# A change to a kernel

A Trainium2 kernel in raw Bass. Each change is traced through the code before it is run; then its result is given, and at the end why.

## The inputs

From the reference program:

~~~python
kernel_name = 'mk_xattn_ffn_d2_seqx_r8_0dfbd4'
~~~

The reference program's inputs, by name, type and shape:

~~~text
x: float32 [4, 256, 256]
ctx_2048: float32 [4, 256, 256]
L0_ffn_router_w: float32 [32, 256]
L0_ffn_router_b: float32 [32]
L0_ffn_gate_w: float32 [32, 192, 256]
L0_ffn_up_w: float32 [32, 192, 256]
L0_ffn_down_w: float32 [32, 256, 192]
L0_ffn_shared_gate_w: float32 [192, 256]
L0_ffn_shared_up_w: float32 [192, 256]
L0_ffn_shared_down_w: float32 [256, 192]
L1_xattn_gamma: float32 []
L1_ffn_gate_w: float32 [8, 256]
L1_ffn_w1: float32 [8, 176, 256]
L1_ffn_w2: float32 [8, 176, 256]
L1_ffn_w3: float32 [8, 256, 176]
L1_ffn_sw1: float32 [352, 256]
L1_ffn_sw2: float32 [352, 256]
L1_ffn_sw3: float32 [256, 352]
~~~

## The kernel

This version passes the check below. Parts that the changes do not touch are left out, as marked.

~~~python
from contextlib import ExitStack
import numpy as np
import concourse.bass as bass
from concourse import mybir
ALU = mybir.AluOpType
ACT = mybir.ActivationFunctionType
AX = mybir.AxisListType
F32 = mybir.dt.float32
F16 = mybir.dt.float16
BF16 = mybir.dt.bfloat16
I32 = mybir.dt.int32
U32 = mybir.dt.uint32
P = 128
LN_EPS = 1e-5
FP8_MAX = 448.0
ACT_EPS = 1e-4
W_EPS = 1e-6
ROUTED_SCALE = 1.8
UNROLL = 8
BUFS = 4
EARLY = 9
HEAD = 32
class Moe:
    def __init__(self, name, E, K, half, shared, n_tok):
        self.name, self.E, self.K, self.J, self.S = name, E, K, half, shared
        most = (n_tok * K + (P - 1) * E) // P
        self.tiles = -(-most // UNROLL) * UNROLL
        self.gu = 2 * 2 * 2 * half
def mk_xattn_ffn(nc, x, ctx, ctxT, router_w0, router_b0, w_gu0, w_dn0, gamma, router_w1, w_gu1, w_dn1, out):
    NT, _, H = x.shape
    C = H // P
    n_tok = NT * P
    NB = ctx.shape[0]
    HPT = P // HEAD
    SCALE = float(HEAD) ** -0.5
# ... lines 36 to 39 left out
    with ExitStack() as es:
        def sb(name, shape, dt=F32):
            return es.enter_context(nc.sbuf_tensor(name, shape, dt))
        def sem(name):
            return es.enter_context(nc.semaphore(name))
        bank = [es.enter_context(nc.psum_tensor(f"bank{i}", [P, 512], F32)) for i in range(8)]
        W_COLS = (L0.S + L0.E) * L0.stride
        arena = sb("arena", [P, W_COLS])
        x_sb = sb("x_sb", [P, NT, H])
        xn = sb("xn", [P, NT, H])
        ident = sb("ident", [P, P])
        ident16 = sb("ident16", [P, P], BF16)
# ... lines 52 to 71 left out
        st = sb("st", [P, NT, 6])
        mv = sb("mv", [P, NT, 2])
        ve = sb("ve", [P, NT])
        nt = sb("nt", [P, NT])
        rstd = sb("rstd", [P, NT])
        amc = sb("amc", [P, 16])
        amx = sb("amx", [P, 16])
# ... lines 79 to 85 left out
        def routed(name, shape_of, dt=F32, rows=P):
            flat = sb(name, [rows, max(int(np.prod(shape_of(L))) for L in (L0, L1))], dt)
            for L in (L0, L1):
                shape = shape_of(L)
                v = flat[:, 0:int(np.prod(shape))]
                small[L.name][name] = v.rearrange("p (t k) -> p t k", t=shape[0]) if len(shape) == 2 else v
        routed("lg", lambda L: (NT, L.E))
        routed("m16", lambda L: (NT, L.E), BF16)
        for n in ("top", "idxf"):
            routed(n, lambda L: (NT, 8))
        routed("idx", lambda L: (NT, 8), U32)
        for n, dt in (("rw", F32), ("slotf", F32), ("tf", F32), ("pf", F32), ("sloti", I32), ("ti", I32), ("pi", I32),
                      ("back", U32)):
            routed(n, lambda L: (NT, L.K), dt)
# ... lines 100 to 107 left out
        routed("te", lambda L: (L.tiles,), rows=1)
        routed("etab", lambda L: (L.tiles,), I32, rows=1)
        for n in ("nm", "rsum", "rinv"):
            small[n] = sb("att_" + n, [P, 4, 2])
        def part(at, cols):
            return arena[:, at:at + cols], at + cols
        LATE = 6
# ... lines 115 to 121 left out
        wq = wq.bitcast(BF16).rearrange("p (b k n) -> p b k n", b=NB, k=C)
        v_x = xn[:].rearrange("p t h -> p (t h)")
        qx = ysb[:].rearrange("p s h -> p (s h)").bitcast(BF16)
        xqT = xg[:].rearrange("p s h -> p (s h)").bitcast(BF16).rearrange("p (t k m) -> p t k m", t=NT, k=C)
        RS = {}
# ... lines 127 to 144 left out
        w1_all, at = part(at, (L1.S + L1.E) * L1.stride)
        k_sb, at = part(at, NB * C * H)
        vT, at = part(at, NB * C * H)
        k_sb = k_sb.rearrange("p (t n) -> p t n", t=NT)
        vT = vT.rearrange("p (b k n) -> p b k n", b=NB, k=C)
        pr_sb, at = part(at, 4 * 2 * H)
# ... lines 151 to 160 left out
        xn_d = {L.name: nc.dram_tensor(L.name + "_xn", (n_tok, H), F32, kind="Internal").ap() for L in (L0, L1)}
        ys_d = {L.name: nc.dram_tensor(L.name + "_ys", (L.tiles * P, H), F32, kind="Internal").ap() for L in (L0, L1)}
# ... lines 163 to 176 left out
        M = {}
        for L in (L0, L1):
# ... lines 179 to 187 left out
            M[L.name] = m
        x2_ready, q_ready, s_done, nm_ready, p_raw, p_ready, tp_done, pT_ready, av_done, x3_ready = (
            sem(n) for n in ("x2_ready", "q_ready", "s_done", "nm_ready", "p_raw", "p_ready", "tp_done", "pT_ready", "av_done", "x3_ready"))
        rinv_ready, p1_ready = sem("rinv_ready"), sem("p1_ready")
        out_ready, stored = sem("out_ready"), sem("stored")
        block = es.enter_context(nc.Block())
        nheads = NT * HPT
        ALONE = 8
        def turns(eng, L, turn):
            n = L.tiles // UNROLL
            turn(0, 0, True, False)
            with eng.Fori(1, n - 1) as g:
                turn(g * UNROLL, g, False, False)
            turn((n - 1) * UNROLL, n - 1, False, True)
        @block.sync
        def _(sp):
# ... lines 204 to 206 left out
            def experts(L, a, b, w_gu, w_dn, done):
                w = arena[:, a * L.stride:b * L.stride].rearrange("p (e c) -> p e c", c=L.stride)
                sp.dma_start(w[:, :, 0:L.gu], w_gu[:, a:b, :]).then_inc(done, 16)
                sp.dma_start(w[0:L.J, :, L.gu:L.stride], w_dn[:, a:b, :]).then_inc(done, 16)
            def store_xn(L):
                m = M[L.name]
                sp.wait_ge(m["xn_ready"], NT)
                sp.dma_start(xn_d[L.name].rearrange("(t p) h -> p t h", p=P), xn[:]).then_inc(m["xn_stored"], 16)
            def store_tiles(L):
                m = M[L.name]
                def turn(base, group, first, last):
                    for j in range(UNROLL):
                        sp.wait_ge(m["y_copied"], base + j + 1)
                        b = j % BUFS
                        sp.dma_start(ys_d[L.name][bass.ds((base + j) * P, P), :], ysb[:, b, :]).then_inc(m["y_stored"][b], 16)
                turns(sp, L, turn)
                for b in range(BUFS):
                    sp.wait_ge(m["y_stored"][b], 16 * (L.tiles // BUFS))
# ... lines 225 to 234 left out
            for b in range(NB):
                if b == 1:
                    sp.wait_ge(rows_back[1], rows_in["m0"])
                sp.dma_start(k_sb[:, C * b:C * b + C, :], ctx[b].rearrange("(k p) n -> p k n", p=P)).then_inc(k_in[b], 16)
                sp.dma_start(vT[:, b], ctxT[b].rearrange("(k p) n -> p k n", p=P)).then_inc(v_in[b], 16)
            for t in range(NT):
# ... lines 241 to 249 left out
        def _(pool):
            step = [0]
            def link(ins):
                step[0] += 1
                ins.then_inc(pool_step, 1)
                pool.wait_ge(pool_step, step[0])
# ... lines 256 to 267 left out
            for buf, pattern, rows in ((iota16, [[1, P]], 0), (iota_e, [[1, L0.E]], 0), (thr, [[P, NT]], 0),
                                       (tokid, [[P, NT]], 1)):
                nc.gpsimd.iota(buf[:], pattern, base=0, channel_multiplier=rows,
                               allow_small_or_imprecise_dtypes=True).then_inc(consts, 1)
            pool.wait_ge(c_mag, 1)
            link(nc.gpsimd.tensor_tensor(v_c, v_c, c_c, ALU.add))
            nc.gpsimd.tensor_tensor(wq.rearrange("p b k n -> p (b k n)"), v_c, c_c, ALU.subtract).then_inc(wq_ready, 1)
            def shared_pass(L, i):
                q = M[L.name]["pass"][i]
                for t in range(NT + 1):
                    if t < NT:
# ... lines 279 to 281 left out
                        nc.gpsimd.tensor_tensor(hh[:, t % 2, 0:2 * L.J], sg[:, t % 2, 0:2 * L.J], up[:, t % 2, 0:2 * L.J],
                                                ALU.mult).then_inc(q["h_ready"], 1)
                    if t >= 1:
                        pool.wait_ge(q["y_copied"], t)
                        nc.gpsimd.tensor_tensor(x_sb[:, t - 1, :], x_sb[:, t - 1, :], ysb[:, (t - 1) % 2, :],
                                                ALU.add).then_inc(q["added"], 1)
            def gathers(L):
                m, d = M[L.name], small[L.name]
                pool.wait_ge(m["xn_stored"], 16)
                pool.wait_ge(m["table"], 1)
                def turn(base, group, first, last):
                    for j in range(UNROLL):
                        s, b = base + j, j % BUFS
                        if not first or j >= BUFS:
                            pool.wait_ge(m["t_done"], s - BUFS + 1)
                        nc.gpsimd.tensor_copy(gidx[:, b:b + 1], d["tab"][:, bass.ds(s, 1)]).then_inc(m["idx_col"], 1)
                        pool.wait_ge(m["idx_col"], s + 1)
                        pool.sem_inc(m["idx_seen"], 1)
                        nc.gpsimd.indirect_dma_start(
                            out=xg[:, b, :], out_offset=None, in_=xn_d[L.name],
                            in_offset=bass.IndirectOffsetOnAxis(ap=gidx[:, b:b + 1], axis=0)).then_inc(m["xg_in"][b], 16)
                turns(pool, L, turn)
            def gather_back(L):
                m, d = M[L.name], small[L.name]
                for b in range(BUFS):
                    pool.wait_ge(m["y_stored"][b], 16 * (L.tiles // BUFS))
                for t in range(NT):
                    for k in range(L.K):
                        nc.gpsimd.indirect_dma_start(
                            out=back_rows[L.name][:, t, k, :], out_offset=None, in_=ys_d[L.name],
                            in_offset=bass.IndirectOffsetOnAxis(ap=d["back"][:, t, k:k + 1], axis=0)
                        ).then_inc(rows_back[t], 16)
            def head_norm(g):
                pool.wait_ge(rinv_ready, g + 1)
                nc.gpsimd.tensor_scalar(pr_sb[:, g % 4, 1, :], pr_sb[:, g % 4, 1, :], small["rinv"][:, g % 4, 1:2],
                                        None, ALU.mult).then_inc(p1_ready, 1)
            shared_pass(L0, 0)
            gathers(L0)
            gather_back(L0)
            for g in range(ALONE, nheads):
                head_norm(g)
            shared_pass(L1, 0)
# ... lines 324 to 326 left out
        def _(act):
# ... lines 328 to 337 left out
            def router_copies(L):
                m = M[L.name]
                for t in range(NT):
                    act.wait_ge(m["rt_T"], t + 1)
                    nc.scalar.activation(RS[L.name]["xT"][:, t].rearrange("p c m -> p (c m)"), bank[t % 2][:, 0:H],
                                         ACT.Copy).then_inc(m["rt_Tsb"], 1)
# ... lines 344 to 351 left out
                        if alone:
                            ins = nc.scalar.activation(up[:, t % 2, 0:J2], bank[4 + t % 2][:, J2:2 * J2], ACT.Copy)
                        ins.then_inc(q["evacuated"], 1)
                    if t >= 1:
                        act.wait_ge(q["ht_done"], t)
                        if t >= 3:
                            act.wait_ge(q["d_done"], t - 2)
                        nc.scalar.activation(hT[0:L.J, (t - 1) % 2].rearrange("p a m -> p (a m)"), bank[6][0:L.J, 0:2 * P],
                                             ACT.Copy).then_inc(q["hT_copied"], 1)
                        if alone:
                            act.wait_ge(q["d_done"], t)
                            if t >= 3:
                                act.wait_ge(q["added"], t - 2)
                            nc.scalar.activation(ysb[:, (t - 1) % 2, :], bank[7][:, 0:H], ACT.Copy).then_inc(q["y_copied"], 1)
            def tiles(L):
                m = M[L.name]
                def xT_copy(s, j, early):
                    act.wait_ge(m["t_done"], s + 1)
                    if not early:
                        act.wait_ge(m["g_done"], s - 1)
                    nc.scalar.activation(xT[:, j % 2].rearrange("p c m -> p (c m)"), bank[j % 2][:, 0:H],
                                         ACT.Copy).then_inc(m["xT_copied"], 1)
                def turn(base, group, first, last):
                    if first:
                        xT_copy(0, 0, True)
                    for j in range(UNROLL):
                        s = base + j
                        if not (last and j == UNROLL - 1):
                            xT_copy(s + 1, j + 1, first and j + 1 < 2)
                        act.wait_ge(m["g_done"], s + 1)
                        if not first or j >= 2:
                            act.wait_ge(m["h_ready"], s - 1)
                        nc.scalar.activation(sg[:, j % 2, 0:2 * L.J], bank[2 + j % 2][:, 0:2 * L.J],
                                             ACT.Silu).then_inc(m["sg_ready"], 1)
                turns(act, L, turn)
            router_copies(L0)
            shared_pass(L0, 0, True)
            tiles(L0)
            act.wait_ge(M["m0"]["exp_in"], 1)
            nc.scalar.activation(small["m0"]["rw"][:], small["m0"]["rw"][:], ACT.Exp).then_inc(M["m0"]["exp_out"], 1)
            def softmax_exp(g):
                act.wait_ge(nm_ready, g + 1)
                if g >= 4:
                    act.wait_ge(tp_done, g - 3)
                for q in range(2):
                    nc.scalar.activation(pr_sb[:, g % 4, q, :], bank[g % 4][:, q * H:(q + 1) * H], ACT.Exp,
                                         bias=small["nm"][:, g % 4, q:q + 1],
                                         accum_out=small["rsum"][:, g % 4, q:q + 1]).then_inc(p_raw, 1)
            def pT_copy(g):
                act.wait_ge(tp_done, g + 1)
                if g >= 2:
                    act.wait_ge(av_done, g - 1)
                nc.scalar.activation(pT_sb[:, g % 2].rearrange("p k q -> p (k q)"), bank[4 + g % 2][:],
                                     ACT.Copy).then_inc(pT_ready, 1)
            for g in range(3):
                softmax_exp(g)
            for g in range(nheads):
                pT_copy(g)
                if g + 3 < nheads:
                    softmax_exp(g + 3)
            router_copies(L1)
            act.wait_ge(M["m1"]["exp_in"], 1)
            nc.scalar.activation(small["m1"]["lg"][:], small["m1"]["lg"][:], ACT.Exp).then_inc(M["m1"]["exp_out"], 1)
            shared_pass(L1, 0, True)
            tiles(L1)
            shared_pass(L1, 1, False)
        @block.vector
        def _(dve):
            step = [0]
            def link(ins):
                step[0] += 1
                ins.then_inc(dve_step, 1)
                dve.wait_ge(dve_step, step[0])
            V = nc.vector
            def layernorm(tiles, dst_ready=None, scale=1.0, arrived=None):
                a, b = tiles[0], tiles[-1] + 1
                for t in tiles:
                    if arrived is not None and t % 2 == 0:
                        dve.wait_ge(arrived[t // 2], 16)
                    ins = V.bn_stats(st[:, t, :], x_sb[:, t, :])
                link(ins)
                for t in tiles:
                    ins = V.bn_aggr(mv[:, t, :], st[:, t, :])
                link(ins)
                v, r, w = ve[:, a:b], rstd[:, a:b], nt[:, a:b]
                link(V.tensor_scalar(v, mv[:, a:b, 1], LN_EPS, None, ALU.add))
                link(V.tensor_scalar(r.bitcast(I32), v.bitcast(I32), -0.5, float(0x5F3759DF), ALU.mult, ALU.add))
                for _ in range(3):
                    link(V.tensor_tensor(w, v, r, ALU.mult))
                    link(V.scalar_tensor_tensor(out=w, in0=w, scalar=-0.5, in1=r, op0=ALU.mult, op1=ALU.mult))
                    link(V.scalar_tensor_tensor(out=r, in0=w, scalar=1.5, in1=r, op0=ALU.add, op1=ALU.mult))
                if scale != 1.0:
                    link(V.tensor_scalar(r, r, scale, None, ALU.mult))
                for t in tiles:
                    ins = V.tensor_scalar(xn[:, t, :], x_sb[:, t, :], mv[:, t, 0:1], rstd[:, t:t + 1],
                                          ALU.subtract, ALU.mult)
                    if dst_ready is not None:
                        ins.then_inc(dst_ready, 1)
                return ins
            def power_of_two(c, v):
                link(V.tensor_scalar(c.bitcast(I32), v.bitcast(I32), 0x7F800000, None, ALU.bitwise_and))
                return V.tensor_scalar(c, c, 2.0 ** -6, 1.5 * 2.0 ** 20, ALU.max, ALU.mult)
            dve.wait_ge(ctxT_in, 16)
            ctx16 = v_c.rearrange("p (a n) -> p a n", n=P)
            V.tensor_reduce(amc[:], ctx16, AX.X, ALU.max, apply_absolute_value=True).then_inc(amc_ready, 1)
            dve.wait_ge(consts, 8)
            dve.wait_ge(amcT_done, 1)
            link(V.tensor_reduce(col16[0:16, :], bank[2][0:16, 0:P], AX.X, ALU.max))
            V.tensor_scalar(diag[0:16, :], ident[0:16, 0:16], col16[0:16, :], None, ALU.mult).then_inc(diag_ready, 1)
            dve.wait_ge(amb_done, 1)
            link(V.tensor_scalar(safe_c[:], bank[3][:, 0:16], W_EPS, None, ALU.max))
            link(V.reciprocal(rin_c[:], safe_c[:]))
            link(V.tensor_scalar(rin_c[:], rin_c[:], FP8_MAX, None, ALU.mult))
            link(V.tensor_tensor(ctx16, ctx16, rin_c[:].unsqueeze(2).broadcast_to([P, 16, P]), ALU.mult))
            power_of_two(c_c, v_c).then_inc(c_mag, 1)
            link(layernorm(range(NT), arrived=x_in))
            xn16 = v_x.rearrange("p (a n) -> p a n", n=P)
            link(V.tensor_reduce(amx[:], xn16, AX.X, ALU.max, apply_absolute_value=True))
            link(V.tensor_scalar(amx[:], amx[:], ACT_EPS, None, ALU.max))
            link(V.reciprocal(rin_x[:], amx[:]))
            link(V.tensor_scalar(rin_x[:], rin_x[:], FP8_MAX, None, ALU.mult))
            link(V.tensor_scalar(safe_c[:], safe_c[:], 1.0 / FP8_MAX, 1.0 / FP8_MAX, ALU.mult, ALU.mult))
            for t in range(NT):
                b = t // 2
                V.tensor_tensor(dq[:, t], amx[:, C * t:C * t + C].unsqueeze(2).broadcast_to([P, C, C]),
                                safe_c[:, 4 * b:4 * b + 4].rearrange("p (k n) -> p k n", k=C), ALU.mult)
            n = NT * H // 2
            for i in range(2):
                v, c = v_x[:, i * n:(i + 1) * n], c_x[:, i * n:(i + 1) * n]
                v16 = v.rearrange("p (a n) -> p a n", n=P)
                link(V.tensor_tensor(v16, v16, rin_x[:, 8 * i:8 * i + 8].unsqueeze(2).broadcast_to([P, 8, P]), ALU.mult))
                link(power_of_two(c, v))
                link(V.tensor_tensor(v, v, c, ALU.add))
                V.tensor_tensor(qx[:, i * n:(i + 1) * n], v, c, ALU.subtract).then_inc(xq_ready, 1)
            for t in range(NT):
                dve.wait_ge(xp_done, t + 1)
                for k in range(C):
                    for n in range(C):
                        ins = V.scalar_tensor_tensor(
                            out=x_sb[:, t, n * P:(n + 1) * P], in0=bank[4 + t % 2][:, k * H + n * P:k * H + (n + 1) * P],
                            scalar=dq[:, t, k, n:n + 1], in1=x_sb[:, t, n * P:(n + 1) * P], op0=ALU.mult, op1=ALU.add)
                        if n == C - 1 and k < C - 1:
                            link(ins)
                ins.then_inc(x1_ready, 1)
            dve.wait_ge(x1_ready, NT)
            def routing(L):
                m, d, r = M[L.name], small[L.name], RS[L.name]
                E, K = L.E, L.K
                dve.wait_ge(m["logits"], NT)
                link(V.tensor_copy(d["lg"][:], bank[2][:, 0:NT * E].rearrange("p (t e) -> p t e", t=NT)))
                if L is L1:
# ... lines 503 to 505 left out
                    dve.wait_ge(m["exp_out"], 1)
                    link(V.tensor_reduce(d["s2"][:], d["lg"][:], AX.X, ALU.add))
                    link(V.reciprocal(d["s2"][:], d["s2"][:]))
                    link(V.tensor_tensor(d["lg"][:], d["lg"][:], d["s2"][:].unsqueeze(2).broadcast_to([P, NT, E]),
                                         ALU.mult))
                for t in range(NT):
                    ins = V.max(d["top"][:, t, :], d["lg"][:, t, :])
# ... lines 513 to 519 left out
                with nc.allow_low_precision(reason="sums of at most one 1"):
                    V.tensor_reduce(d["m16"][:], r["oh"].rearrange("p t k e -> p t e k"), AX.X,
                                    ALU.add).then_inc(m["mask"], 1)
                if L is L0:
                    V.tensor_tensor(d["rw"][:], d["top"][:, :, 0:K], d["top"][:, :, 0:1].broadcast_to([P, NT, K]),
                                    ALU.subtract).then_inc(m["exp_in"], 1)
                else:
                    V.tensor_copy(d["rw"][:], d["top"][:, :, 0:K])
                dve.wait_ge(m["counts"], 1)
                link(V.tensor_copy(d["cnt"][0:E, :], bank[3][0:E, 0:1]))
                link(V.tensor_scalar(d["junk"][0:E, :], thr[0:E, :], d["cnt"][0:E, :], None, ALU.is_lt, ALU.add,
                                     accum_out=d["ntc"][0:E, :]))
                V.tensor_scalar(d["ntr"][0:E, :], ones16[0:E, :], d["ntc"][0:E, :], None, ALU.mult).then_inc(m["ntiles"], 1)
                dve.wait_ge(m["starts"], 1)
                link(V.tensor_copy(d["endc"][0:E, :], bank[3][0:E, 8:9]))
                V.tensor_scalar(d["cmp"][0:E, :], iota16[0:E, 0:L.tiles], d["endc"][0:E, :], None,
                                ALU.is_ge).then_inc(m["cmp"], 1)
                link(V.tensor_scalar(d["startb"][:], bank[3][:, 16:16 + E], float(P), None, ALU.mult))
                link(V.tensor_tensor(r["base"], bank[2][:, 0:NT * E].rearrange("p (t e) -> p t e", t=NT),
                                     d["startb"][:].unsqueeze(1).broadcast_to([P, NT, E]), ALU.add))
                link(V.tensor_tensor(r["pr"], r["oh"], r["base"].unsqueeze(2).broadcast_to([P, NT, K, E]), ALU.mult))
                link(V.tensor_reduce(d["slotf"][:], r["pr"], AX.X, ALU.add))
                V.tensor_copy(d["back"][:], d["slotf"][:])
                link(V.tensor_copy(d["sloti"][:], d["slotf"][:]))
# ... lines 544 to 547 left out
                for t in range(NT):
                    for k in range(K):
                        V.tensor_scalar(r["pos1"][:, t * K + k, :], iota16[:], d["pf"][:, t, k:k + 1], None, ALU.is_equal)
                        V.tensor_scalar(r["til1"][:, t * K + k, :], iota16[:, 0:L.tiles], d["tf"][:, t, k:k + 1],
                                        tokid[:, t:t + 1], ALU.is_equal, ALU.mult).then_inc(m["onehots"], 1)
                dve.wait_ge(m["owner"], 1)
                link(V.tensor_scalar(d["te"][:], bank[1][0:1, 0:L.tiles], float(E - 1), None, ALU.min))
                V.tensor_scalar(d["etab"][:], d["te"][:], float(L.S), float(L.stride), ALU.add,
                                ALU.mult).then_inc(m["table_e"], 1)
                dve.wait_ge(m["tokens"], 1)
                V.tensor_copy(d["tab"][:], bank[0][:, 0:L.tiles]).then_inc(m["table"], 1)
            def tiles(L):
                m = M[L.name]
                J2 = 2 * L.J
                def ht_copy(s, j, early):
                    dve.wait_ge(m["ht_done"], s + 1)
                    if not early:
                        dve.wait_ge(m["d_done"], s - 1)
                    V.tensor_copy(hT[0:L.J, j % 2].rearrange("p a m -> p (a m)"),
                                  bank[4 + j % 2][0:L.J, 0:2 * P]).then_inc(m["hT_copied"], 1)
                def y_copy(s, j, first, group):
                    dve.wait_ge(m["d_done"], s + 1)
                    if not first or j >= BUFS:
                        dve.wait_ge(m["y_stored"][j % BUFS], 16 * (group * (UNROLL // BUFS) + j // BUFS))
                    V.tensor_copy(ysb[:, j % BUFS, :], bank[6 + j % 2][:, 0:H]).then_inc(m["y_copied"], 1)
                def turn(base, group, first, last):
                    for j in range(UNROLL):
                        s = base + j
                        if not (first and j == 0):
                            ht_copy(s - 1, j - 1, first and j - 1 < 2)
                        dve.wait_ge(m["sg_ready"], s + 1)
                        if not first or j >= 2:
                            dve.wait_ge(m["ht_done"], s - 1)
                        V.tensor_tensor(hh[:, j % 2, 0:J2], sg[:, j % 2, 0:J2], bank[2 + j % 2][:, J2:2 * J2],
                                        ALU.mult).then_inc(m["h_ready"], 1)
                        if not (first and j == 0):
                            y_copy(s - 1, j - 1, first, group)
                    if last:
                        ht_copy(base + UNROLL - 1, UNROLL - 1, False)
                        y_copy(base + UNROLL - 1, UNROLL - 1, False, group)
                turns(dve, L, turn)
            def combine(L, t, ready):
                m, d, rows = M[L.name], small[L.name], back_rows[L.name]
                dve.wait_ge(rows_back[t], rows_in[L.name])
                for k in range(L.K):
                    ins = V.scalar_tensor_tensor(out=x_sb[:, t, :], in0=rows[:, t, k, :], scalar=d["rw"][:, t, k:k + 1],
                                                 in1=x_sb[:, t, :], op0=ALU.mult, op1=ALU.add)
                    if k < L.K - 1:
                        link(ins)
                ins.then_inc(ready, 1)
            layernorm(range(NT), M["m0"]["xn_ready"])
            routing(L0)
            tiles(L0)
            d = small["m0"]
            dve.wait_ge(M["m0"]["exp_out"], 1)
            link(V.tensor_reduce(d["s2"][:], d["rw"][:], AX.X, ALU.add))
            link(V.reciprocal(d["s2"][:], d["s2"][:]))
            link(V.tensor_scalar(d["s2"][:], d["s2"][:], ROUTED_SCALE, None, ALU.mult))
            link(V.tensor_tensor(d["rw"][:], d["rw"][:], d["s2"][:].unsqueeze(2).broadcast_to([P, NT, L0.K]), ALU.mult))
            def head_max(g):
                dve.wait_ge(s_done, g + 1)
                if g >= 4:
                    dve.wait_ge(p_raw, 2 * g - 6)
                V.tensor_reduce(small["nm"][:, g % 4, :], bank[g % 4][:].rearrange("p (q k) -> p q k", q=2),
                                AX.X, ALU.max, negate=True).then_inc(nm_ready, 1)
            def head_inverse(g):
                dve.wait_ge(p_raw, 2 * g + 2)
                if g >= ALONE + 4:
                    dve.wait_ge(p1_ready, g - 3 - ALONE)
                V.reciprocal(small["rinv"][:, g % 4, :], small["rsum"][:, g % 4, :]).then_inc(rinv_ready, 1)
                dve.wait_ge(rinv_ready, g + 1)
                for q in range(2 if g < ALONE else 1):
                    ins = V.tensor_scalar(pr_sb[:, g % 4, q, :], pr_sb[:, g % 4, q, :], small["rinv"][:, g % 4, q:q + 1],
                                          None, ALU.mult)
                ins.then_inc(p_ready, 1)
            def tile_out(t):
                dve.wait_ge(av_done, HPT * (t + 1))
                V.scalar_tensor_tensor(out=x_sb[:, t, :], in0=bank[6 + t % 2][:, 0:H], scalar=gamma_sb[:], in1=x_sb[:, t, :],
                                       op0=ALU.mult, op1=ALU.add).then_inc(x3_ready, 1)
            def take(t):
                combine(L0, t, x2_ready)
                dve.wait_ge(x2_ready, t + 1)
            dve.wait_ge(small_in, 64)
            dve.wait_ge(M["m0"]["pass"][0]["added"], NT)
            take(0)
            layernorm([0], q_ready, SCALE)
            take(1)
            layernorm([1], q_ready, SCALE)
            between = {}
            for t in range(2, NT, 2):
                before = HPT * t - 6 if t > 2 else 3
                between.setdefault(before - 1, []).append(lambda t=t: take(t))
                between.setdefault(before, []).append(lambda t=t: take(t + 1))
                between.setdefault(before + 1, []).append(lambda t=t: layernorm([t, t + 1], q_ready, SCALE))
            for g in range(3):
                head_max(g)
            for g in range(2):
                head_inverse(g)
            for g in range(nheads):
                for work in between.get(g, []):
                    work()
                if g + 3 < nheads:
                    head_max(g + 3)
                if g + 2 < nheads:
                    head_inverse(g + 2)
                if g % HPT == 1 and g > HPT:
                    tile_out(g // HPT - 1)
            tile_out(NT - 1)
            dve.wait_ge(x3_ready, NT)
            layernorm(range(NT), M["m1"]["xn_ready"])
            routing(L1)
            tiles(L1)
            q, J2 = M["m1"]["pass"][1], 2 * L1.J
            dve.wait_ge(M["m1"]["pass"][0]["added"], NT)
            for t in range(NT + 1):
                if t < NT:
                    dve.wait_ge(q["evacuated"], t + 1)
                    if t >= 2:
                        dve.wait_ge(q["ht_done"], t - 1)
                    V.tensor_tensor(hh[:, t % 2, 0:J2], sg[:, t % 2, 0:J2], bank[4 + t % 2][:, J2:2 * J2],
                                    ALU.mult).then_inc(q["h_ready"], 1)
                if t >= 1:
                    dve.wait_ge(q["d_done"], t)
                    V.tensor_tensor(x_sb[:, t - 1, :], x_sb[:, t - 1, :], bank[7][:, 0:H], ALU.add).then_inc(q["added"], 1)
            dve.wait_ge(q["added"], NT)
            for t in range(NT):
                combine(L1, t, out_ready)
        @block.tensor
        def _(pe):
            T = nc.tensor
            pe.wait_ge(consts, 8)
            pe.wait_ge(amc_ready, 1)
            T.transpose(bank[2][0:16, 0:P], amc[:], ident[:]).then_inc(amcT_done, 1)
            pe.wait_ge(diag_ready, 1)
            T.matmul(bank[3][:, 0:16], ones32[0:16, :], diag[0:16, :], start=True, stop=True).then_inc(amb_done, 1)
            for i in range(2):
                pe.wait_ge(xq_ready, i + 1)
                b16 = bank[i][:].bitcast(BF16)
                for a in range(8):
                    ins = T.transpose(b16[:, a * P:(a + 1) * P], qx[:, (8 * i + a) * P:(8 * i + a + 1) * P], ident16[:])
                ins.then_inc(xqT_done, 1)
                pe.wait_ge(wq_ready, 1)
                pe.wait_ge(xqT_sb, i + 1)
                for t in range(4 * i, 4 * i + 4):
                    if t >= 2:
                        pe.wait_ge(x1_ready, t - 1)
                    for k in range(C):
                        ins = T.matmul(bank[4 + t % 2][:, k * H:(k + 1) * H], xqT[:, t, k, :], wq[:, t // 2, k, :],
                                       start=True, stop=True)
                    ins.then_inc(xp_done, 1)
            class Pass:
                def __init__(self, L, i):
                    self.L, self.i, self.t = L, i, 0
                def steps(self, n):
                    L, q = self.L, M[self.L.name]["pass"][self.i]
                    J2, off = 2 * L.J, self.i * L.stride
                    for t in range(self.t, self.t + n):
                        if t < NT:
                            if t >= 2:
# ... lines 707 to 712 left out
                        if t >= 1:
# ... lines 714 to 721 left out
                            if t >= 2:
                                pe.wait_ge(q["y_copied"] if self.i == 0 else q["added"], t - 1)
                            for a in range(2):
                                ins = T.matmul(bank[7][:, 0:H], hT[0:L.J, (t - 1) % 2, a, :],
# ... lines 726 to 729 left out
            def routing(L, rw, rb, w_in):
                m, d, r = M[L.name], small[L.name], RS[L.name]
                E, K = L.E, L.K
                def turn_rows(t):
                    pe.wait_ge(m["xn_ready"], t + 1)
                    if t >= 2:
                        pe.wait_ge(m["rt_Tsb"], t - 1)
                    for c in range(C):
                        ins = T.transpose(bank[t % 2][:, c * P:(c + 1) * P], xn[:, t, c * P:(c + 1) * P], ident[:])
                    ins.then_inc(m["rt_T"], 1)
                turn_rows(0)
                for t in range(NT):
# ... lines 742 to 745 left out
                    if rb is not None:
                        T.matmul(o, ones32[0:1, :], rb[:], start=True, stop=False)
                    for c in range(C):
                        ins = T.matmul(o, r["xT"][:, t, c, :], rw[:, c, :], start=(c == 0 and rb is None), stop=(c == C - 1))
                    ins.then_inc(m["logits"], 1)
                shared = Pass(L, 0)
# ... lines 752 to 756 left out
                ins.then_inc(m["counts"], 1)
                T.matmul(bank[2][:, 0:NT * E], tri16[:], d["m16"][:].rearrange("p t e -> p (t e)"), start=True, stop=False,
                         skip_group_check=True)
                for t in range(NT - 1):
                    n = NT - 1 - t
                    T.matmul(bank[2][:, (t + 1) * E:NT * E], ones16[:],
                             d["m16"][:, t:t + 1, :].broadcast_to([P, n, E]), start=False, stop=(t == NT - 2),
                             skip_group_check=True)
                pe.wait_ge(m["ntiles"], 1)
                T.matmul(bank[3][:, 16:16 + E], d["ntr"][0:E, :], tri16[0:E, 0:E], start=True, stop=True)
                T.matmul(bank[3][0:E, 8:9], tri_in16[0:E, 0:E], d["ntr"][0:E, 0:1], start=True, stop=True).then_inc(m["starts"], 1)
                pe.wait_ge(m["cmp"], 1)
                T.matmul(bank[1][0:1, 0:L.tiles], ones16[0:E, 0:1], d["cmp"][0:E, :], start=True,
                         stop=True).then_inc(m["owner"], 1)
                shared.steps(4)
                for a in range(NT * K):
# ... lines 773 to 777 left out
            def tiles(L):
                m, d = M[L.name], small[L.name]
                J2 = 2 * L.J
                top = (L.S + L.E - 1) * L.stride
                pe.wait_ge(m["table_e"], 1)
                def weights_of(s):
                    return pe.value_load(d["etab"][0:1, bass.ds(s, 1)], min_val=0, max_val=top)
                def turn_in(s, j, group, early):
                    pe.wait_ge(m["xg_in"][j % BUFS], 16 * (group * (UNROLL // BUFS) + j // BUFS + 1))
                    if not early:
                        pe.wait_ge(m["xT_copied"], s - 1)
                    for c in range(C):
                        ins = T.transpose(bank[j % 2][:, c * P:(c + 1) * P], xg[:, j % BUFS, c * P:(c + 1) * P], ident[:])
                    ins.then_inc(m["t_done"], 1)
                def gate_up(j, c, off):
                    return T.matmul(bank[2 + j % 2][:, 0:2 * J2], xT[:, j % 2, c, :],
                                    arena[:, bass.ds(off + c * 2 * J2, 2 * J2)], start=(c == 0), stop=(c == C - 1))
                def turn_h(s, j, early):
                    pe.wait_ge(m["h_ready"], s + 1)
                    if not early:
                        pe.wait_ge(m["hT_copied"], s - 1)
                    for a in range(2):
                        ins = T.transpose(bank[4 + j % 2][0:L.J, a * P:(a + 1) * P], hh[:, j % 2, a * L.J:(a + 1) * L.J],
                                          ident[:])
                    ins.then_inc(m["ht_done"], 1)
                def down(s, j, off, early):
                    pe.wait_ge(m["hT_copied"], s + 1)
                    if not early:
                        pe.wait_ge(m["y_copied"], s - 1)
                    for a in range(2):
                        ins = T.matmul(bank[6 + j % 2][:, 0:H], hT[0:L.J, j % 2, a, :],
                                       arena[0:L.J, bass.ds(off + L.gu + a * H, H)], start=(a == 0), stop=(a == 1))
                    ins.then_inc(m["d_done"], 1)
                def turn(base, group, first, last):
                    before = None if first else weights_of(base - 1)
                    off = weights_of(base)
                    for j in range(UNROLL):
                        s = base + j
                        early = first and j < 2
                        pe.wait_ge(m["xT_copied"], s + 1)
                        if not early:
                            pe.wait_ge(m["h_ready"], s - 1)
                        gate_up(j, 0, off)
                        if before is not None:
                            turn_h(s - 1, j - 1, first and j - 1 < 2)
                        if not (last and j == UNROLL - 1):
                            turn_in(s + 1, j + 1, group, first and j + 1 < 2)
                        gate_up(j, 1, off).then_inc(m["g_done"], 1)
                        after = weights_of(s + 1) if j + 1 < UNROLL else None
                        if before is not None:
                            down(s - 1, j - 1, before, first and j - 1 < 2)
                        before, off = off, after
                    if last:
                        turn_h(base + UNROLL - 1, UNROLL - 1, False)
                        down(base + UNROLL - 1, UNROLL - 1, before, False)
                turn_in(0, 0, 0, True)
                turns(pe, L, turn)
            pe.wait_ge(small_in, 64)
            routing(L0, rw0, rb0, (w_shared, 32))
            pe.wait_ge(w_early, 32 * -(-(L0.E - LATE) // EARLY))
            pe.wait_ge(w_late, 32)
            tiles(L0)
            def scores(g):
                t = g // HPT
                pe.wait_ge(k_in[t // 2], 16)
                pe.wait_ge(q_ready, t + 1)
                if g >= 4:
                    pe.wait_ge(p_raw, 2 * g - 4)
                for q in range(2):
                    for h in (g, g + 1):
                        r0 = (h % HPT) * HEAD
                        ins = T.matmul(bank[h % 4][:, q * H:(q + 1) * H], xn[r0:r0 + HEAD, t, q * P:(q + 1) * P],
                                       k_sb[r0:r0 + HEAD, t, :], start=True, stop=True, tile_position=(r0, 0))
                        if q == 1:
                            ins.then_inc(s_done, 1)
            def turn_p(g):
                pe.wait_ge(p_ready, g + 1)
                if g >= ALONE:
                    pe.wait_ge(p1_ready, g + 1 - ALONE)
                if g >= 2:
                    pe.wait_ge(pT_ready, g - 1)
                for k in range(2):
                    for q in range(2):
                        ins = T.transpose(bank[4 + g % 2][:, (2 * k + q) * P:(2 * k + q + 1) * P],
                                          pr_sb[:, g % 4, q, k * P:(k + 1) * P], ident[:])
                ins.then_inc(tp_done, 1)
            def values(g):
                t, r0 = g // HPT, (g % HPT) * HEAD
                pe.wait_ge(v_in[t // 2], 16)
                pe.wait_ge(pT_ready, g + 1)
                if t >= 2:
                    pe.wait_ge(x3_ready, t - 1)
                for k in range(2):
                    row = (t % 2) * P + r0
                    ins = T.matmul(bank[6 + t % 2][r0:r0 + HEAD, 0:H], vT[:, t // 2, k, row:row + HEAD],
                                   pT_sb[:, g % 2, k, :], start=(k == 0), stop=(k == 1), tile_position=(0, r0))
                ins.then_inc(av_done, 1)
            scores(0)
            for g in range(nheads + 1):
                if g % 2 == 0 and g + 2 < nheads:
                    scores(g + 2)
                if g < nheads:
                    turn_p(g)
                if g >= 1:
                    values(g - 1)
            routing(L1, rw1, None, (w1_in, 32))
            tiles(L1)
            Pass(L1, 1).steps(NT + 1)
def kernel(**inputs):
    import numpy as np
    import concourse.bacc as bacc
    from concourse.bass_utils import run_bass_kernel_spmd
    a = {k: np.asarray(v) for k, v in inputs.items()}
    def chunks(w):
        n, h = w.shape
        return np.ascontiguousarray(w.T.reshape(h // P, P, n).transpose(1, 0, 2))
    def experts(gate, up, down):
        e, i, h = gate.shape
        gu = np.concatenate([gate, up], axis=1).transpose(2, 0, 1).reshape(h // P, P, e, 2 * i).transpose(1, 2, 0, 3)
        dn = down.transpose(2, 0, 1).reshape(2, i // 2, e, h).transpose(1, 2, 0, 3)
        return np.ascontiguousarray(gu.reshape(P, e, -1)), np.ascontiguousarray(dn.reshape(i // 2, e, -1))
    def halves(w, i, axis):
        return np.stack(np.split(w, w.shape[axis] // i, axis=axis))
    i0 = a["L0_ffn_gate_w"].shape[1]
    gu0, dn0 = experts(*(np.concatenate([halves(a["L0_ffn_shared_" + n], i0, ax), a["L0_ffn_" + n]])
                         for n, ax in (("gate_w", 0), ("up_w", 0), ("down_w", 1))))
    i1 = a["L1_ffn_w1"].shape[1]
    gu1, dn1 = experts(*(np.concatenate([halves(a["L1_ffn_s" + n], i1, ax), a["L1_ffn_" + n]])
                         for n, ax in (("w1", 0), ("w2", 0), ("w3", 1))))
    x = a["x"]
    H = x.shape[2]
    arrays = {
        "x": x.reshape(-1, P, H), "ctx": a["ctx_2048"], "ctxT": np.ascontiguousarray(a["ctx_2048"].transpose(0, 2, 1)),
        "router_w0": chunks(a["L0_ffn_router_w"]), "router_b0": a["L0_ffn_router_b"].reshape(1, -1),
        "w_gu0": gu0, "w_dn0": dn0, "gamma": a["L1_xattn_gamma"].reshape(1, 1),
        "router_w1": chunks(a["L1_ffn_gate_w"]), "w_gu1": gu1, "w_dn1": dn1,
    }
    arrays = {k: np.ascontiguousarray(v) for k, v in arrays.items()}
    nc = bacc.Bacc("TRN2", target_bir_lowering=False, num_devices=1)
    args = [nc.dram_tensor(n, v.shape, mybir.dt.from_np(v.dtype), kind="ExternalInput").ap() for n, v in arrays.items()]
    out = nc.dram_tensor("out", arrays["x"].shape, F32, kind="ExternalOutput").ap()
    mk_xattn_ffn(nc, *args, out)
    r = run_bass_kernel_spmd(nc, [arrays], core_ids=[0])
    return r.results[0]["out"].reshape(x.shape)
~~~

## The check

Each version is built for the chip and then run in the instruction-level simulator with its race detector on. The run must end, and the outputs must be finite and agree with the reference within bounds. A version can fail by a data race, a semaphore race, a deadlock, NaN or inf, wrong values, a read of memory that it has not written, or a refusal by the build. The simulator fills memory that was never written with NaN and refuses most reads of bytes that still belong to an earlier tile.

## Change 1, to the kernel above

~~~diff
--- before.py
+++ after.py
@@ -403,12 +403,12 @@
                     act.wait_ge(av_done, g - 1)
                 nc.scalar.activation(pT_sb[:, g % 2].rearrange("p k q -> p (k q)"), bank[4 + g % 2][:],
                                      ACT.Copy).then_inc(pT_ready, 1)
-            for g in range(3):
-                softmax_exp(g)
+            softmax_exp(0)
+            softmax_exp(1)
             for g in range(nheads):
                 pT_copy(g)
-                if g + 3 < nheads:
-                    softmax_exp(g + 3)
+                if g + 2 < nheads:
+                    softmax_exp(g + 2)
             router_copies(L1)
             act.wait_ge(M["m1"]["exp_in"], 1)
             nc.scalar.activation(small["m1"]["lg"][:], small["m1"]["lg"][:], ACT.Exp).then_inc(M["m1"]["exp_out"], 1)
@@ -433,15 +433,20 @@
                 for t in tiles:
                     ins = V.bn_aggr(mv[:, t, :], st[:, t, :])
                 link(ins)
-                v, r, w = ve[:, a:b], rstd[:, a:b], nt[:, a:b]
-                link(V.tensor_scalar(v, mv[:, a:b, 1], LN_EPS, None, ALU.add))
-                link(V.tensor_scalar(r.bitcast(I32), v.bitcast(I32), -0.5, float(0x5F3759DF), ALU.mult, ALU.add))
+                h, r, w = ve[:, a:b], rstd[:, a:b], nt[:, a:b]
+                link(V.tensor_scalar(h, mv[:, a:b, 1], LN_EPS, -0.5 / scale ** 2, ALU.add, ALU.mult))
+                link(V.tensor_scalar(r.bitcast(I32), h.bitcast(I32), -0.5, float(0x5F3759DF - 2 ** 30 - 2 ** 22),
+                                     ALU.mult, ALU.add))
                 for _ in range(3):
-                    link(V.tensor_tensor(w, v, r, ALU.mult))
-                    link(V.scalar_tensor_tensor(out=w, in0=w, scalar=-0.5, in1=r, op0=ALU.mult, op1=ALU.mult))
+                    if len(tiles) > 2:
+                        link(V.tensor_tensor(w, h, r, ALU.mult))
+                        link(V.tensor_tensor(w, w, r, ALU.mult))
+                    else:
+                        for t in tiles:
+                            ins = V.tensor_scalar(nt[:, t:t + 1], rstd[:, t:t + 1], ve[:, t:t + 1], rstd[:, t:t + 1],
+                                                  ALU.mult, ALU.mult)
+                        link(ins)
                     link(V.scalar_tensor_tensor(out=r, in0=w, scalar=1.5, in1=r, op0=ALU.add, op1=ALU.mult))
-                if scale != 1.0:
-                    link(V.tensor_scalar(r, r, scale, None, ALU.mult))
                 for t in tiles:
                     ins = V.tensor_scalar(xn[:, t, :], x_sb[:, t, :], mv[:, t, 0:1], rstd[:, t:t + 1],
                                           ALU.subtract, ALU.mult)
@@ -639,17 +644,16 @@
                 between.setdefault(before - 1, []).append(lambda t=t: take(t))
                 between.setdefault(before, []).append(lambda t=t: take(t + 1))
                 between.setdefault(before + 1, []).append(lambda t=t: layernorm([t, t + 1], q_ready, SCALE))
-            for g in range(3):
-                head_max(g)
-            for g in range(2):
-                head_inverse(g)
+            head_max(0)
+            head_max(1)
+            head_inverse(0)
             for g in range(nheads):
                 for work in between.get(g, []):
                     work()
-                if g + 3 < nheads:
-                    head_max(g + 3)
                 if g + 2 < nheads:
-                    head_inverse(g + 2)
+                    head_max(g + 2)
+                if g + 1 < nheads:
+                    head_inverse(g + 1)
                 if g % HPT == 1 and g > HPT:
                     tile_out(g // HPT - 1)
             tile_out(NT - 1)
@@ -837,19 +841,18 @@
             pe.wait_ge(w_early, 32 * -(-(L0.E - LATE) // EARLY))
             pe.wait_ge(w_late, 32)
             tiles(L0)
-            def scores(g):
+            def scores(g, q):
                 t = g // HPT
                 pe.wait_ge(k_in[t // 2], 16)
                 pe.wait_ge(q_ready, t + 1)
                 if g >= 4:
                     pe.wait_ge(p_raw, 2 * g - 4)
-                for q in range(2):
-                    for h in (g, g + 1):
-                        r0 = (h % HPT) * HEAD
-                        ins = T.matmul(bank[h % 4][:, q * H:(q + 1) * H], xn[r0:r0 + HEAD, t, q * P:(q + 1) * P],
-                                       k_sb[r0:r0 + HEAD, t, :], start=True, stop=True, tile_position=(r0, 0))
-                        if q == 1:
-                            ins.then_inc(s_done, 1)
+                for h in (g, g + 1):
+                    r0 = (h % HPT) * HEAD
+                    ins = T.matmul(bank[h % 4][:, q * H:(q + 1) * H], xn[r0:r0 + HEAD, t, q * P:(q + 1) * P],
+                                   k_sb[r0:r0 + HEAD, t, :], start=True, stop=True, tile_position=(r0, 0))
+                    if q == 1:
+                        ins.then_inc(s_done, 1)
             def turn_p(g):
                 pe.wait_ge(p_ready, g + 1)
                 if g >= ALONE:
@@ -872,10 +875,11 @@
                     ins = T.matmul(bank[6 + t % 2][r0:r0 + HEAD, 0:H], vT[:, t // 2, k, row:row + HEAD],
                                    pT_sb[:, g % 2, k, :], start=(k == 0), stop=(k == 1), tile_position=(0, r0))
                 ins.then_inc(av_done, 1)
-            scores(0)
+            scores(0, 0)
+            scores(0, 1)
             for g in range(nheads + 1):
-                if g % 2 == 0 and g + 2 < nheads:
-                    scores(g + 2)
+                if g // 2 * 2 + 2 < nheads:
+                    scores(g // 2 * 2 + 2, g % 2)
                 if g < nheads:
                     turn_p(g)
                 if g >= 1:
~~~

### Trace

1. The hunks in order.
 - ACT attention loop: `softmax_exp` runs two heads ahead of `pT_copy` instead of three. It touches `pr_sb` and `rsum` slots g % 4, banks 0-3, `p_raw`.
 - `layernorm`: `ve` now holds a negative half of the variance, with the scale folded in. The seed constant changes, the Newton product is formed another way, and the closing scale multiply goes. It touches `ve`, `nt`, `rstd`, `dve_step`.
 - DVE head loop: `head_max` runs two ahead (was three) and `head_inverse` one ahead (was two). It touches `nm`, `rinv`, `pr_sb`, `nm_ready`, `p_ready`, `rinv_ready`.
 - `scores(g, q)`: a call does one half of the query rows for two heads.
 - PE loop: half q=0 is issued on even trips and q=1 on odd ones. It touches banks 0-3 and `s_done`.

2. Layernorm algebra. Let v = var + eps and u = v / scale². `link(V.tensor_scalar(h, mv[:, a:b, 1], LN_EPS, -0.5 / scale ** 2, ALU.add, ALU.mult))` gives h = -u/2. With w = h·r·r, the update `(w + 1.5) * r` is r(1.5 - 0.5·u·r²), Newton for u^-0.5 = scale·v^-0.5. The removed final multiply is therefore already included. For SCALE = 32^-0.5 the factor is -16; for scale 1.0 it is -0.5.

3. Is the seed right for a negative float? The int32 of h's bits is -2^31 + bits(u) - 2^23. Multiplied by -0.5 this is 2^30 - bits(u)/2 + 2^22. Adding `0x5F3759DF - 2 ** 30 - 2 ** 22` leaves 0x5F3759DF - bits(u)/2, the usual seed for u. The Trainium skill's VectorE page says integer operands are converted to fp32 and are exact only below 2^24. The magnitude near 2^30 loses roughly 64 to 128 units of about 2^23 per binade, so the seed's relative error grows by about 1e-5, which three Newton steps remove. The result is positive and below 2^31, so no overflow occurs.

4. The short path: `V.tensor_scalar(nt[:, t:t + 1], rstd[:, t:t + 1], ve[:, t:t + 1], rstd[:, t:t + 1], ALU.mult, ALU.mult)` computes r·h·r. Both pointer scalars are F32 [P, 1], which meets the same-dtype rule on the scalar-operand page. All operands begin at partition 0 in SBUF. With tiles [t, t+1], columns a:b are exactly those two. Could the next STT read a stale first column? Only the second op carries the increment, but VectorE is strict FIFO and the two write disjoint columns; `link(ins)` waits for the later one before the STT reads `w`. The preceding writers of `ve` and `rstd` are both linked. For range(NT), length 8, the two tensor_tensor ops are each linked.

5. PE trips, with HPT = 4. Taking nheads as NT·4 = 32 (eight tiles, from `rin_x[:, 8 * i:8 * i + 8]` and four `t` per half):
 - Before the loop: heads 0 and 1, both halves; `s_done` = 2.
 - g=0: scores(2,0), turn_p(0).
 - g=1: scores(2,1), `s_done` = 4, turn_p(1), values(0).
 - g=2: scores(4,0), waiting on `p_raw` >= 4.
 - g=28 and 29: scores(30,0) and (30,1), `s_done` = 32. At g=30 to 32 the guard is false.
 Every half of every head is produced once.

6. Can a reader see half a bank? `s_done` increments only under `if q == 1`, and the q=0 matmul for that bank was issued earlier; the tensor page says matmuls complete in program order. `head_max(g)` waits `s_done` >= g + 1, so both halves have landed. The q=1 matmul with start=True clears bits over the bank, but not data, and the q=0 half receives no later accumulation. The two writes into bank h % 4 use row tile (h % 4)·32 both times; the intervening transposes and values go to banks 4-7. So no two row tiles share a bank here.

7. Overwriting banks: scores(g,·) waits `p_raw` >= 2g - 4, which is exp 0 through g - 3 finished. Those are the last readers of banks g % 4 and (g + 1) % 4. For exp to have run, `nm_ready` had passed, so `head_max` had finished too. For scores(4,0) that is exp(0) and exp(1).

8. Deadlock at the start. DVE does head_max(0), head_max(1), head_inverse(0), giving `p_ready` = 1. PE g=0 passes turn_p(0). DVE at g=0 blocks in head_max(2) on `s_done` >= 3, which PE supplies at g=1 before turn_p(1). Then head_inverse(1) needs `p_raw` >= 4; ACT issued exp(1) before its loop. `p_ready` = 2 frees turn_p(1). ACT pT_copy(0) gets `tp_done` = 1 from turn_p(0), then exp(2) gets `nm_ready` = 3. DVE g=1: head_max(3) sees `s_done` = 4 and head_inverse(2) sees `p_raw` = 6. The chain advances.

9. General even trip g: head_max(g+2) on DVE trip g needs scores(g+2,1) on PE trip g+1, behind turn_p(g). That needs `p_ready` g+1 from head_inverse(g), on DVE trip g-1. Values(g-1) needs pT_copy(g-1), behind exp(g), whose maximum came on DVE trip g-2. scores(g+2,0) needs `p_raw` >= 2g, exp(g-1), behind pT_copy(g-3). All of these look backwards.

10. The interleaved work: take(2), take(3) and layernorm([2,3]) run on DVE trips 2, 3 and 4. scores(8,0), on PE trip 6, needs `q_ready` >= 3. PE trip 5 needs `p_ready` 6 from head_inverse(5) on DVE trip 4; that trip's head_max(6) needs scores(6,1), issued at PE trip 5 ahead of turn_p(5). There is no cycle. For t=4 the layernorm is on trip 11 and scores(16,0) on PE trip 14; for t=6, trips 19 and 22. Apart from DVE's own `dve_step` and `x2_ready`, `take` waits only on `rows_back`, which Pool fills before head_norm.

11. tile_out(0) on DVE trip 5 needs `av_done` 4, values(3) on PE trip 4, whose turn_p(4) needs head_inverse(4) from DVE trip 3. values(8) on PE trip 9 needs `x3_ready` 1, already given. At g=8, turn_p also needs `p1_ready` 1: Pool's head_norm(8) follows `rinv_ready` 9, from DVE trip 7.

12. Slot reuse at distance four: exp(g) overwrites `pr_sb` and `rsum` after `tp_done` >= g-3, so turn_p(g-4) and the inverse before it are finished. head_max(g) waits `p_raw` >= 2g-6, exp(g-4) done with `nm`. head_inverse(g) waits `p1_ready` g-11, head_norm(g-4) done with `rinv`. These waits do not depend on the lead, and a shorter lead puts less in flight.

13. The tail: exp(31) comes at ACT g=29, head_max(31) at DVE g=29, head_inverse(31) at g=30, and turn_p(31) at PE g=31. tile_out(NT - 1) follows the loop, with values(31) at PE g=32. Aliases of `back_rows` and the pass steps lie in omitted lines; the shorter lead only delays head writes relative to the takes.

14. Weighing: no fault was found. The riskiest new access is the split write of a score bank, closed by `if q == 1: ins.then_inc(s_done, 1)` together with matmul completion order. The next is the negative-bits seed, which the algebra closes. The forecast is that the version passes.

Verdict before the run: it passes the check (chance of passing: 92 in 100).

### Result

The version passed the check.

## Why change 1 passed

A near version deadlocked:

~~~text
DeadlockException: Deadlock detected!
simulate(): machine quiescent with 46 timeline(s) still parked — deadlock:
  core 0 I-1274: parked on SemWait { wait: SyncWait { sync_type: semaphore, id: 240, ant_name: Some("nm_ready"), wait_mode: sem_ge_imm, wait_value: Some(3), wait_reg: None }, receive_overhead_ns: 8 }
  core 0 I-217: parked on SemWait { wait: SyncWait { sync_type: semaphore, id: 185, ant_name: Some("m1_xn_ready"), wait_mode: sem_ge_imm, wait_value: Some(8), wait_reg: None }, receive_overhead_ns: 0 }
[cut]
~~~

From that version to this one:

~~~diff
--- before.py
+++ after.py
@@ -404,10 +404,10 @@
                 nc.scalar.activation(pT_sb[:, g % 2].rearrange("p k q -> p (k q)"), bank[4 + g % 2][:],
                                      ACT.Copy).then_inc(pT_ready, 1)
-            for g in range(3):
-                softmax_exp(g)
+            softmax_exp(0)
+            softmax_exp(1)
             for g in range(nheads):
                 pT_copy(g)
-                if g + 3 < nheads:
-                    softmax_exp(g + 3)
+                if g + 2 < nheads:
+                    softmax_exp(g + 2)
             router_copies(L1)
             act.wait_ge(M["m1"]["exp_in"], 1)
@@ -645,15 +645,14 @@
                 between.setdefault(before, []).append(lambda t=t: take(t + 1))
                 between.setdefault(before + 1, []).append(lambda t=t: layernorm([t, t + 1], q_ready, SCALE))
-            for g in range(3):
-                head_max(g)
-            for g in range(2):
-                head_inverse(g)
+            head_max(0)
+            head_max(1)
+            head_inverse(0)
             for g in range(nheads):
                 for work in between.get(g, []):
                     work()
-                if g + 3 < nheads:
-                    head_max(g + 3)
                 if g + 2 < nheads:
-                    head_inverse(g + 2)
+                    head_max(g + 2)
+                if g + 1 < nheads:
+                    head_inverse(g + 1)
                 if g % HPT == 1 and g > HPT:
                     tile_out(g // HPT - 1)
~~~

The weak spot is the split of `scores`. The q=1 halves of heads g+2 and g+3, which alone raise `s_done`, are now issued on PE trip g+1, behind `turn_p(g)` on the even trip g. So `s_done` 3 needs `turn_p(0)`, which waits `p_ready` >= 1 from `head_inverse(0)`.

In the near version the vector queue runs `head_max` for 0, 1 and 2 before any `head_inverse`. `head_max(2)` waits `s_done` >= 3, `turn_p(0)` waits for `head_inverse(0)`, and that stands behind `head_max(2)` on the same queue: a cycle. The message agrees: I-1274 is parked on `nm_ready` >= 3, the wait of `softmax_exp(2)`, which only `head_max(2)` meets. The printed part does not show the vector or PE waits, so those two are read from the code.

Here `head_max(0)`, `head_max(1)`, `head_inverse(0)` come first. `p_ready` reaches 1, `turn_p(0)` goes, PE trip 1 issues `scores(2, 1)`, and `head_max(2)` passes. The scalar queue's lead of two fits the same order: `pT_copy(0)` precedes `softmax_exp(2)`. The deciding rule, that each engine's queue waits in order, comes from the code's queues and the skill pages, which give VectorE and ScalarE strict FIFO queues and TensorE's matmuls program order.

The trace in hindsight. The forecast was right. Step 8 decided it: `head_inverse(0)` comes before `head_max(2)`, and `scores(2, 1)` before `turn_p(1)`. Step 13 correctly puts the last `softmax_exp` at ACT g=29. Step 12's "a shorter lead puts less in flight" is true but misses that the split of `scores` requires `head_inverse(0)` ahead of `head_max(2)`, an order that the shorter lead brings; step 14 ranks the split write above that order. Step 3 is slightly loose: "roughly 64 to 128 units" is the fp32 spacing near 2^30, with rounding half of that; the conclusion stands. Step 13 leaves the aliases in omitted lines open, and step 9 rests on printed waits. The pass settles the seed and the order for the simulator only; a chip run is not run.

To carry over. When a producer's signal is moved behind another wait on its queue, recount how far ahead each consumer queue runs before it supplies that wait, starting with the prologue.
